# A change to a kernel

A Trainium2 kernel in Tile. Each change is traced through the code before it is run; then its result is given, and at the end why.

## The inputs

From the reference program:

~~~python
kernel_name = 'mk_adaln_attn_ffn_d2_seqx_r4_6bc801'
~~~

The reference program's inputs, by name, type and shape:

~~~text
x: float32 [2, 1024, 256]
itok_B_0_6: int32 [2]
itok_B_0_7: int32 [2]
itok_Sx32_0_1023: int32 [1024, 32]
condB_uprev: float32 [2]
itok_B_0_8: int32 [2]
mask_SxS_bk0: bool [1024, 1024]
mask_Sx32_bk1: bool [1024, 32]
L0_cond_down_w: float32 [8, 256, 128]
L0_cond_down_b: float32 [8, 128]
L0_cond_up_w: float32 [8, 128, 256]
L0_cond_up_b: float32 [8, 256]
L0_cond_ln_g: float32 [8, 256]
L0_cond_ln_b: float32 [8, 256]
L0_attn_key: float32 [4, 256, 256]
L0_attn_value: float32 [4, 256, 256]
L0_attn_time_maa_x: float32 [256]
L0_attn_time_maa_w: float32 [256]
L0_attn_time_maa_k: float32 [256]
L0_attn_time_maa_v: float32 [256]
L0_attn_time_maa_r: float32 [256]
L0_attn_time_maa_w1: float32 [256, 128]
L0_attn_time_maa_w2: float32 [4, 32, 256]
L0_attn_time_decay: float32 [256]
L0_attn_time_decay_w1: float32 [256, 64]
L0_attn_time_decay_w2: float32 [64, 256]
L0_attn_time_faaaa: float32 [4, 64]
L0_attn_W_r: float32 [256, 256]
L0_attn_W_k: float32 [256, 256]
L0_attn_W_v: float32 [256, 256]
L0_attn_W_o: float32 [256, 256]
L0_attn_ln_w: float32 [256]
L0_attn_ln_b: float32 [256]
L0_cond2_W1: float32 [256, 1024]
L0_cond2_b1: float32 [1024]
L0_cond2_W2: float32 [1024, 192]
L0_cond2_b2: float32 [192]
L0_cond2_We: float32 [8, 1024, 64]
L0_cond2_be: float32 [8, 64]
L0_ffn_Wg: float32 [256, 8]
L0_ffn_W1: float32 [8, 256, 1024]
L0_ffn_b1: float32 [8, 1024]
L0_ffn_W2: float32 [8, 1024, 256]
L0_ffn_b2: float32 [8, 256]
L1_cond_Wq: float32 [256, 256]
L1_cond_bq: float32 [256]
L1_cond_Wk: float32 [256, 256]
L1_cond_bk: float32 [256]
L1_cond_Wv: float32 [256, 256]
L1_cond_bv: float32 [256]
L1_cond_Wo: float32 [256, 256]
L1_cond_bo: float32 [256]
L1_attn_Wq: float32 [256, 16, 64]
L1_attn_Wk: float32 [256, 16, 64]
L1_attn_Wv: float32 [256, 16, 64]
L1_attn_Wo: float32 [16, 64, 256]
L1_cond2_W1: float32 [10, 256, 64]
L1_cond2_b1: float32 [10, 64]
L1_cond2_W2: float32 [10, 64, 256]
L1_cond2_b2: float32 [10, 256]
L1_cond2_gamma: float32 [10, 256]
L1_cond2_beta: float32 [10, 256]
L1_ffn_W_r: float32 [256, 256]
L1_ffn_W_k: float32 [256, 256]
L1_ffn_W_v: float32 [256, 256]
L1_ffn_mu_r: float32 [256]
L1_ffn_mu_k: float32 [256]
~~~

## The kernel

This version passes the check below. Parts that the changes do not touch are left out, as marked.

~~~python
from contextlib import ExitStack
import concourse.bass as bass
import concourse.tile as tile
from concourse import mybir
from concourse.ap import dram_disjoint_views
from concourse.masks import make_identity
from concourse._compat import with_exitstack
F32 = mybir.dt.float32
I32 = mybir.dt.int32
U8 = mybir.dt.uint8
AF = mybir.ActivationFunctionType
ALU = mybir.AluOpType
AX = mybir.AxisListType
PSUM = bass.MemoryType.PSUM
DRAM = bass.MemoryType.DRAM
P = 128
B = 2
S = 1024
T = B * S
C = 256
CK = 512
NCK = T // CK
NBLK = T // P
E = 8
CAP = 512
NSLOT = E * CAP
NEAR = 256
BIG = 1.0e30
VEC_W = dict(
    maa_x=2, maa_w=2, maa_k=2, maa_v=2, maa_r=2, td=2, u=2, lnw=2, lnb=2,
    c2b1=8, c2b2=2, mb1=64, bq=2, bk=2, odd=2, bv=2, bo=2, mur=2, muk=2,
)
VEC_AT = {}
_at = 0
for _n, _w in VEC_W.items():
    VEC_AT[_n] = (_at, _at + _w)
    _at += _w
NVEC = _at
def cols(widths):
    at, out = 0, {}
    for n, w in widths:
# ... lines 42 to 53 stand in the diff
    def vec(self, name, i=0, n=1):
        a, _ = VEC_AT[name]
        return self.vecs[:, a + i : a + i + n]
def staggered(items, *steps):
    for i in range(len(items) + len(steps) - 1):
        for j, step in enumerate(steps):
            if 0 <= i - j < len(items):
                step(items[i - j])
def part(t, table, name, c=None):
    a, b = table[name]
    v = t[:, a:b]
    return v if c is None else v.rearrange("p (c n) -> p c n", c=c)
def setup(k, ctx):
    nc, tc, ins = k.nc, k.tc, k.ins
# ... lines 68 to 79 stand in the diff
    nc.vector.memset(k.avg, 1.0 / C)
    k.avg64 = cp.tile([P, P], F32, name="avg64")
    nc.vector.memset(k.avg64, 0.0)
    for h in range(2):
        nc.vector.memset(k.avg64[64 * h : 64 * h + 64, 64 * h : 64 * h + 64], 1.0 / 64)
    k.ones = cp.tile([P, P], F32, name="ones")
    nc.vector.memset(k.ones, 1.0)
    k.eps = {}
# ... lines 88 to 97 stand in the diff
def load_cond2_0(k, pool):
    nc, ins = k.nc, k.ins
    k.c2w1 = pool.tile([P, 2, 1024], F32, name="c2w1")
    nc.sync.dma_start(out=k.c2w1, in_=ins["c2w1"])
    k.c2w2, k.c2b2 = [], []
    for b in range(B):
        i = nc.sync.value_load(ins["ids"][0:1, 2 + b : 3 + b], min_val=0, max_val=7)
        w = pool.tile([P, 8, C], F32, name=f"c2w2_{b}")
        nc.sync.dma_start(out=w[:, :, 0:192], in_=ins["c2w2"])
        nc.sync.dma_start(out=w[:, :, 192:256], in_=ins["c2we"][bass.ds(i, 1)].rearrange("o p k f -> p (o k) f"))
        v = pool.tile([P, 2], F32, name=f"c2b2_{b}")
        nc.vector.tensor_copy(v[:, 0:1], k.vec("c2b2", 0))
        nc.vector.tensor_copy(v[0:64, 1:2], k.vec("c2b2", 1)[0:64])
        nc.sync.dma_start(out=v[64:128, 1:2], in_=ins["c2be"][bass.ds(i, 1)].rearrange("o p f -> p (o f)"))
        k.c2w2.append(w)
        k.c2b2.append(v)
def load_late(k, pool):
    nc, ins = k.nc, k.ins
    k.wf = pool.tile([P, NWF], F32, name="wf")
    nc.sync.dma_start(out=k.wf, in_=ins["wf"])
    k.d2 = []
    for b in range(B):
        i = nc.sync.value_load(ins["ids"][0:1, 4 + b : 5 + b], min_val=0, max_val=9)
# ... lines 121 to 209 stand in the diff
        k.nc.vector.tensor_copy(q[:, :, 0:1], it["prev"]["q"][:, :, CK : CK + 1])
    else:
        k.nc.vector.memset(q[:, :, 0:1], 0.0)
    yield from adapter_steps(k, sp, pp, x, it["ch"], q[:, :, 1:], tables, names, hid)
def together(order, **steps):
    for i in order:
        if i in steps:
            next(steps[i])
def tmix_in(k, x, r, kk, w, v):
    nc, tc = k.nc, k.tc
    wa = k.wa
    w1 = part(wa, WA, "w1", 2)
    W = {n: part(wa, WA, n, 2) for n in "rkv"}
    dw1 = part(wa, WA, "dw1", 2)
    w2 = part(wa, WA, "w2")
    dw2 = part(wa, WA, "dw2")
    with (
        tiles(tc, name="mxs", bufs=1) as sp,
# ... lines 228 to 233 stand in the diff
            return adapted(k, sp, ap, x, it, (k.d0, D0), ("wd", "wu", "bd", "bu"), P)
        def mix(it):
            cur = it["q"][:, :, 1:]
            xx = sp.tile([P, 2, CK], F32, name="xx", bufs=2)
            nc.vector.tensor_sub(xx, it["q"][:, :, 0:CK], cur)
            xm = sp.tile([P, 2, CK], F32, name="xm")
            for c in range(2):
                nc.vector.scalar_tensor_tensor(
                    xm[:, c, :], xx[:, c, :], k.vec("maa_x", c), cur[:, c, :], ALU.mult, ALU.add
                )
            pm = ap.tile([P, CK], F32, name="pa")
            for c in range(2):
                nc.tensor.matmul(pm, lhsT=w1[:, c, :], rhs=xm[:, c, :], start=c == 0, stop=c == 1)
            m = sp.tile([P, CK], F32, name="m")
            nc.scalar.activation(m, pm, AF.Tanh)
            mixed = it["mixed"] = {n: sp.tile([P, 2, CK], F32, name=f"x{n}", bufs=2) for n in "wkvr"}
            yield
            for c in range(2):
                pf = [bank(f) for f in range(4)]
                for f in range(4):
                    fs = slice(f * 32, f * 32 + 32)
                    nc.tensor.matmul(pf[f], lhsT=w2[fs, c * P : (c + 1) * P], rhs=m[fs, :], start=True, stop=True)
                for f, n in enumerate("wkvr"):
                    t = mixed[n][:, c, :]
                    nc.vector.scalar_tensor_tensor(t, pf[f], k.vec(f"maa_{n}", c), xx[:, c, :], ALU.add, ALU.mult)
                    nc.gpsimd.tensor_add(t, t, cur[:, c, :])
                yield
        def project(it):
            b, l0 = it["ch"] // 2, (it["ch"] % 2) * CK
# ... lines 263 to 271 stand in the diff
                    pr = bank(at + c)
                    for i in range(2):
                        nc.tensor.matmul(
                            pr, lhsT=W[n][:, i, c * P : (c + 1) * P], rhs=mixed[n][:, i, :], start=i == 0, stop=i == 1
# ... lines 276 to 286 stand in the diff
                pv = bank(2 + j // 2, (P, 2, C))
                for jj in range(2):
                    for i in range(2):
                        nc.tensor.matmul(
                            pv[:, jj, :],
                            lhsT=mixed["v"][:, i, (j + jj) * P : (j + jj + 1) * P],
                            rhs=W["v"][:, i, :],
                            start=i == 0,
                            stop=i == 1,
                        )
                blk = (b * S + l0) // P + j
                nc.scalar.copy(v[:, blk : blk + 2, :], pv)
                yield
        its = [dict(ch=ch) for ch in range(NCK)]
        for i in range(NCK + 2):
            steps = {}
            for n, at, step in (("a", i, adapt), ("m", i - 1, mix), ("p", i - 2, project)):
# ... lines 304 to 310 stand in the diff
    M = NC - 1
    H = P // 2
    halves = [slice(i * H, i * H + H) for i in range(2)]
    with (
        tiles(tc, name="wka", bufs=1) as ap,
        tiles(tc, name="wks", bufs=2) as sp,
        tiles(tc, name="wkp", bufs=1, space=PSUM) as pp,
        tiles(tc, name="wkq", bufs=1, space=PSUM) as qp,
    ):
        eye = ap.tile([P, H], F32, name="eye")
        nc.vector.tensor_add(eye, k.ident[:, 0:H], k.ident[:, H:P])
        A = [ap.tile([P, 2, 2, NC, P], F32, name=f"A{b}") for b in range(B)]
        tot = [w[b].rearrange("p c t -> p (c t)") for b in range(B)]
        for b in range(B):
            nc.gpsimd.memset(A[b][halves[1], :, :, :, H:P].rearrange("p a c n t -> p (a c n) t"), 0.0)
        def scores(b, rr, take):
            ps = [pp.tile([P, 2, NC, H], F32, name=f"sc{par}") for par in range(2)]
            for c in range(2):
                for ck in range(NC):
                    for half in range(2):
                        ts = slice(ck * P + half * H, ck * P + (half + 1) * H)
                        for par in range(2):
                            nc.tensor.matmul(
                                ps[par][halves[half], c, ck, :],
                                lhsT=kk[b][halves[par], c, ts],
                                rhs=rr[halves[par], c, ts],
# ... lines 337 to 341 left out
        def decay(b, l):
# ... lines 343 to 345 left out
            kv = kk[b].rearrange("p c (n two h) -> p (c n) two h", two=2, h=h)
            rv = r[b].rearrange("p c (n two h) -> p (c n) two h", two=2, h=h)
            nc.gpsimd.tensor_mul(kv[:, :, 0, :], kv[:, :, 0, :], t2[:, :, 1].unsqueeze(2).to_broadcast([P, n, h]))
            nc.vector.tensor_mul(rv[:, :, 1, :], rv[:, :, 1, :], t2[:, :, 0].unsqueeze(2).to_broadcast([P, n, h]))
# ... lines 350 to 352 left out
        def last(b):
            ps = [pp.tile([P, 2, NC, H], F32, name=f"sc{par}") for par in range(2)]
            for c in range(2):
                for ck in range(NC):
                    for par in range(2):
                        nc.tensor.matmul(
                            ps[par][halves[0], c, ck, :],
                            lhsT=kk[b][halves[par], c, ck * P : ck * P + H],
# ... lines 361 to 370 left out
        def states(b):
            kt = sp.tile([P, NC, C], F32, name="ru")
            for n in range(0, M, 2):
                e = min(n + 2, M)
                pk = qp.tile([P, 2, C], F32, name="pk")
                for ck in range(n, e):
                    for c in range(2):
                        nc.tensor.transpose(
                            pk[:, ck - n, c * P : (c + 1) * P], kk[b][:, c, ck * P : (ck + 1) * P], k.ident
                        )
                nc.scalar.copy(kt[:, n:e, :], pk[:, 0 : e - n, :])
            td = sp.tile([P, 2, H, M], F32, name="td")
            nc.gpsimd.memset(td, 0.0)
            nc.vector.tensor_copy(
                td[:, :, :, 1:M],
                tot[b].rearrange("p (c n) -> p c n", c=2)[:, :, 1:M].unsqueeze(2).to_broadcast([P, 2, H, M - 1]),
            )
            pd = sp.tile([P, S], F32, name="tot0")[:, 0 : 2 * H * M].rearrange("p (c j n) -> p c j n", c=2, j=H)
            for c in range(2):
# ... lines 390 to 400 left out
                nc.scalar.copy(pd[:, c], pu[:, 0:M, :].rearrange("p n j -> p j n"))
            st = sp.tile([P, 2, H, M], F32, name="st")
            flat = [t.rearrange("p c j n -> p (c j n)") for t in (st, td, pd)]
            nc.vector.tensor_tensor_scan(flat[0], flat[1], flat[2], 0.0, ALU.mult, ALU.add)
            return st
        def output(b, st):
            for n in range(0, NC, 2):
                py = [qp.tile([P, 2, 2, 2, H], F32, name=f"py{half}") for half in range(2)]
                for c in range(2):
                    for i in range(2):
                        ck = n + i
                        for par in range(2):
                            o = c * P + par * H
                            for half, hs in enumerate(halves):
                                nc.tensor.matmul(
                                    py[half][halves[par], c, i].rearrange("p a t -> p (a t)"),
                                    lhsT=v[hs, b * NC + ck, o : o + H],
                                    rhs=A[b][hs, par, c, ck, :],
# ... lines 419 to 422 left out
                        for own in range(2 if ck else 0):
                            for half, hs in enumerate(halves):
                                at = half if own == 0 else 1 - half
                                nc.tensor.matmul(
                                    py[half][hs, c, i, own],
                                    lhsT=st[hs, c, :, ck - 1],
                                    rhs=r[b][hs, c, ck * P + at * H : ck * P + (at + 1) * H],
# ... lines 430 to 434 left out
                for a in range(2):
                    t = sp.tile([P, 2, 2, H], F32, name="half")
                    nc.scalar.copy(t, py[0][:, :, :, a])
                    nc.vector.tensor_add(yv[:, :, :, a], t, py[1][:, :, :, 1 - a])
        for b in range(B):
            ru = sp.tile([P, 2, S], F32, name="ru")
            for c in range(2):
                nc.scalar.activation(ru[:, c, :], r[b][:, c, :], AF.Copy, scale=k.vec("u", c))
            scores(b, ru, lambda d, ps: nc.vector.tensor_mul(d, ps, eye.unsqueeze(1).to_broadcast([P, 2 * NC, H])))
        for l in range(6):
            h = 1 << l
            for b in range(B):
                def take(d, ps):
                    dv, pv = (t.rearrange("p g (n two h) -> p g n two h", two=2, h=h)[:, :, :, 1, :] for t in (d, ps))
                    m = k.lvl[:, l].rearrange("p g (n h) -> p g n h", h=h)
                    nc.vector.copy_predicated(dv, m, pv)
                scores(b, r[b], take)
                decay(b, l)
        for b in range(B):
            last(b)
        for b in range(B):
            output(b, states(b))
def tmix_out(k, y, x):
    nc, tc = k.nc, k.tc
    wo = part(k.wa, WA, "o", 2)
    with tiles(tc, name="gos", bufs=2) as sp, tiles(tc, name="gop", bufs=2, space=PSUM) as pp:
        for ch in range(NCK):
            ts = slice(ch * CK, (ch + 1) * CK)
            yn = sp.tile([P, 2, CK], F32, name="yn")
            def emit(c, d, rr):
# ... lines 465 to 472 stand in the diff
                    nc.tensor.matmul(
                        po, lhsT=wo[:, i, c * P : (c + 1) * P], rhs=yn[:, i, :], start=i == 0, stop=i == 1
                    )
                nc.vector.tensor_add(x[:, c, ts], x[:, c, ts], po)
C2CK = [(0, 4), (4, 4), (8, 4), (12, 3), (15, 1)]
def cond2_0(k, x, o, choose, place):
    nc, tc = k.nc, k.tc
    with (
        tiles(tc, name="c2s", bufs=2) as sp,
        tiles(tc, name="c2p", bufs=3, space=PSUM) as pp,
        tiles(tc, name="c2q", bufs=2, space=PSUM) as qp,
    ):
        end = len(C2CK) - 1
        for ch, (b0, nb) in enumerate(C2CK):
            b = b0 * P // S
            n = nb * P
            ts = slice(b0 * P, b0 * P + n)
            h = sp.tile([P, 8, CK], F32, name="h")
            for m in range(8):
                ph = pp.tile([P, CK], F32, name="ph")
                for c in range(2):
                    nc.tensor.matmul(
                        ph[:, 0:n], lhsT=k.c2w1[:, c, m * P : (m + 1) * P], rhs=x[:, c, ts], start=c == 0, stop=c == 1
                    )
                nc.scalar.activation(h[:, m, 0:n], ph[:, 0:n], AF.Gelu, bias=k.vec("c2b1", m))
            if 0 < ch < end:
                place(ch - 1)
            for c in range(2):
# ... lines 501 to 509 left out
                nc.vector.tensor_scalar_add(o[:, c, ts], po[:, 0:n], k.c2b2[b][:, c : c + 1])
# ... lines 511 to 514 left out
def to_tokens(k, pp, src, blk, name):
    nc = k.nc
    pt = pp.tile([P, C], F32, name=name)
    for c in range(2):
        nc.tensor.transpose(pt[:, c * P : (c + 1) * P], src[:, c, blk * P : (blk + 1) * P], k.ident)
    return pt
class Route:
    def __init__(self, k, c2, xs, rp, rt, pp, qp):
        nc = k.nc
        self.k, self.c2, self.rp, self.rt, self.pp, self.qp = k, c2, rp, rt, pp, qp
        nb = CK // P
        self.rows = dram_disjoint_views(xs[:], 2 * NBLK)
        self.ct = rt.tile([P, NBLK, C], F32, name="ct")
        self.L = rt.tile([P, NBLK, E], F32, name="L")
        self.top = rt.tile([P, NBLK], F32, name="top")
        self.oh = [rt.tile([P, n, 2, E], F32, name=f"oh{ch}") for ch, (_, n) in enumerate(C2CK)]
        self.cum = rt.tile([P, NBLK, E], F32, name="cum")
        self.at = rt.tile([P, NBLK, 2], F32, name="at")
# ... lines 533 to 541 left out
        def iota(name, shape, pattern, base, channel):
            t = rt.tile(shape, F32, name=name)
# ... lines 544 to 548 left out
        self.base = [
            iota("base0", [P, nb, E], [[0, nb], [CAP, E]], -1, 0),
            iota("base1", [P, nb, E], [[0, nb], [CAP, E]], NSLOT + CAP, 0),
        ]
        self.own = iota("own", [P, NBLK, 2], [[-P, NBLK], [-T, 2]], -2 * NSLOT, -1)
        self.slot = iota("slot", [P, CAP // P], [[P, CAP // P]], 0, 1)
    def choose(self, ch):
        k = self.k
        nc = k.nc
        wg = part(k.wf, WF, "g", 2)
        b0, nb = C2CK[ch]
        N3 = [P, nb, E]
        bs = slice(b0, b0 + nb)
        pl = self.pp.tile([P, CK // P, E], F32, name="pl")[:, 0:nb]
        for j in range(nb):
            t0 = (b0 + j) * P
            for c in range(2):
                nc.tensor.matmul(
                    pl[:, j, :], lhsT=self.c2[:, c, t0 : t0 + P], rhs=wg[:, c, :], start=c == 0, stop=c == 1
# ... lines 568 to 572 left out
        for kk in range(2):
            if kk == 0:
# ... lines 575 to 577 left out
            nc.vector.reduce_max(mx, left, axis=AX.X)
            cand = self.rt.tile([P, CK // P, E], F32, name="cand", bufs=2)[:, 0:nb]
            nc.vector.tensor_tensor(cand, left, mx.unsqueeze(2).to_broadcast(N3), ALU.is_equal)
            nc.vector.scalar_tensor_tensor(cand, cand, -16.0, self.ie[:, 0:nb], ALU.mult, ALU.add)
            first = self.rt.tile([P, CK // P], F32, name="first", bufs=2)[:, 0:nb]
            nc.vector.tensor_reduce(first, cand, axis=AX.X, op=ALU.min)
            o = self.oh[ch][:, :, kk]
            nc.vector.tensor_tensor(o, cand, first.unsqueeze(2).to_broadcast(N3), ALU.is_equal)
            if kk == 0:
                left = self.rt.tile([P, CK // P, E], F32, name="left", bufs=2)[:, 0:nb]
                nc.vector.scalar_tensor_tensor(left, o, -BIG, L, ALU.mult, ALU.add)
    def place(self, ch):
        k = self.k
        nc = k.nc
        b0, nb = C2CK[ch]
        bs = slice(b0, b0 + nb)
# ... lines 594 to 598 left out
        for j, (j0, r) in enumerate(terms):
            n = nb - j0
            nc.tensor.matmul(
                cum[:, j0:], lhsT=k.ones, rhs=r.to_broadcast([P, n, 2, E]), start=False, stop=j == len(terms) - 1,
# ... lines 603 to 605 left out
        nc.vector.scalar_tensor_tensor(keep, cum, float(CAP), oh, ALU.is_le, ALU.mult)
# ... lines 607 to 610 left out
        at, kept = self.at[:, bs], self.kept[:, bs]
        nc.vector.reduce_sum(kept, keep, axis=AX.X)
        nc.vector.reduce_sum(at, slot, axis=AX.X)
# ... lines 614 to 616 left out
        for kk in range(2):
# ... lines 618 to 656 left out
        nc.vector.reduce_sum(den, ex, axis=AX.X)
# ... lines 658 to 663 left out
        for kk in range(2):
# ... lines 665 to 674 left out
        for ch, (b0, nb) in enumerate(C2CK):
# ... lines 676 to 680 left out
        for kk in range(2):
# ... lines 682 to 687 left out
def load_counts(k, pool):
    nc, ins = k.nc, k.ins
    k.idx = pool.tile([P, 8, 32], F32, name="idx")
    with tiles(k.tc, name="ldc", bufs=1) as lp:
# ... lines 692 to 714 left out
def load_expert(k, wp, e):
    nc, ins = k.nc, k.ins
    w1 = wp.tile([P, 2, 1024], F32, name="w1")
    nc.sync.dma_start(out=w1, in_=ins["mw1"][e])
    w2 = wp.tile([P, 8, C], F32, name="w2")
    nc.sync.dma_start(out=w2, in_=ins["mw2"][e])
    return w1, w2
def moe(k, xs, ys, wp, loaded):
    nc, tc, ins = k.nc, k.tc, k.ins
    with (
        tiles(tc, name="mos", bufs=2) as sp,
        tiles(tc, name="moc", bufs=1) as cp,
        tiles(tc, name="mop", bufs=2, space=PSUM) as pp,
    ):
        b2 = cp.tile([P, E * C], F32, name="b2")
        nc.sync.dma_start(out=b2, in_=ins["mb2"].to_broadcast([P, E * C]))
        for e in range(E):
            w1, w2 = loaded[e]
# ... lines 733 to 765 left out
def combine(k, x, ys):
    nc, tc = k.nc, k.tc
    with tiles(tc, name="mog", bufs=4) as gp, tiles(tc, name="moq", bufs=2, space=PSUM) as pp:
        for b4 in range(NCK):
# ... lines 770 to 788 left out
            for c in range(2):
                ts = slice(b4 * CK, (b4 + 1) * CK)
                nc.vector.tensor_add(x[:, c, ts], x[:, c, ts], po[c])
def load_cond1(k, pool):
    nc, ins = k.nc, k.ins
# ... lines 794 to 804 left out
    nc.scalar.activation(lam, u, AF.Exp, scale=-5.0)
    nc.vector.tensor_scalar_mul(lam, lam, 10.0)
    k.sel = pool.tile([P, B], F32, name="sel")
# ... lines 808 to 818 left out
    with tiles(k.tc, name="farp", bufs=1, space=PSUM) as pp:
# ... lines 820 to 822 left out
def cond1_project(k, x, b, pp, qT, kT, v, keys):
# ... lines 824 to 827 left out
    for t0 in range(0, S, CK):
# ... lines 829 to 851 left out
    for j in range(0, keys // P, 2):
        pv = pp.tile([P, 2, C], F32, name="pv")
        for jj in range(2):
            t0 = b * S + (j + jj) * P
# ... lines 856 to 863 left out
def cond1_divide(k, sp, tp, aU, aT, qs):
# ... lines 865 to 874 left out
    def back():
        pb = tp.tile([P, 4, P], F32, name="pa")
# ... lines 877 to 882 left out
def cond1_output(k, b, o, aT, pp, name):
    nc = k.nc
    wo = part(k.w1c, W1C, "o", 2)
    def step(half, c):
        ts = slice(b * S + half * CK, b * S + (half + 1) * CK)
# ... lines 888 to 893 left out
def cond1_near(k, x, o, ys):
    nc, tc = k.nc, k.tc
    nkb = NEAR // P
    with tiles(tc, name="l1r", bufs=2) as rp:
        its = []
        with tiles(tc, name="l1a", bufs=2, space=PSUM) as pp:
# ... lines 900 to 910 left out
        ):
# ... lines 912 to 925 left out
            def weights(it, half):
                b, q0, g = it["at"]
                for i in (2 * half, 2 * half + 1):
                    pe = sp.tile([P, 2, NEAR], F32, name="pe", bufs=10)
                    for j in range(2):
                        nm = sp.tile([P, 1], F32, name="nm", bufs=4)
# ... lines 932 to 999 left out
    with tiles(tc, name="l1r", bufs=1) as rp:
# ... lines 1001 to 1004 left out
        with tiles(tc, name="l1a", bufs=4, space=PSUM) as pp:
# ... lines 1006 to 1012 left out
        with tiles(tc, name="l1o", bufs=4, space=PSUM) as pp:
            for step in cond1_output(k, b, o, aT, pp, "po"):
                step()
def cond1_heads(k, b, qT, kT, v, aT, sp, pp, tp):
    nc, ins = k.nc, k.ins
    state = {}
    def scores(it):
# ... lines 1020 to 1025 left out
            t = state["bias", qb] = sp.tile([P, S], F32, name="bias")
# ... lines 1027 to 1042 left out
        for i in range(2):
            pe = sp.tile([P, S], F32, name="pe", bufs=4)
            nm = sp.tile([P, 1], F32, name="nm")
# ... lines 1046 to 1099 left out
def attn1(k, ci, x):
# ... lines 1101 to 1105 left out
    with tiles(tc, name="a1r", bufs=1) as rp, tiles(tc, name="a1s", bufs=2) as sp:
# ... lines 1107 to 1132 left out
        for b in range(B):
# ... lines 1134 to 1143 left out
            with tiles(tc, name="a1a", bufs=3, space=PSUM) as pp:
                for m in range(8):
                    ms = slice(m * P, (m + 1) * P)
                    for half in range(2):
                        ts = slice(b * S + half * CK, b * S + (half + 1) * CK)
# ... lines 1149 to 1158 left out
                for half in range(2):
                    hs = slice(half * CK, (half + 1) * CK)
                    for j in range(NB):
                        pv = pp.tile([P, CK], F32, name="pv")
                        t0 = b * S + j * P
                        for c in range(2):
                            nc.tensor.matmul(
                                pv, lhsT=ci[:, c, t0 : t0 + P], rhs=wv[:, c, hs], start=c == 0, stop=c == 1
# ... lines 1167 to 1171 left out
                    pv = pp.tile([P, CK], F32, name="pv")
                    for c in range(2):
                        nc.tensor.matmul(pv[0:G], lhsT=g[:, c, :], rhs=wv[:, c, hs], start=c == 0, stop=c == 1)
                    nc.vector.tensor_copy(sv[0:G, hs], pv[0:G])
# ... lines 1176 to 1180 left out
def attn1_heads(k, b, x, ci, kT, v, sk, sv, masks, rp, sp, pp, yp):
# ... lines 1182 to 1187 left out
    rows = {}
# ... lines 1189 to 1194 left out
    def queries(n):
# ... lines 1196 to 1208 left out
        rows["qT", n // 2] = qT
    def scores(it):
        n, m = it["at"]
# ... lines 1212 to 1216 left out
        hps = [slice(64 * i, 64 * i + 64) for i in range(2)]
        at = 0 if inner(n) else P
        pes4 = it["pe"] = [pes[(it["no"] * 4 + i) % 8] for i in range(4)]
        for pair in range(2):
            ps = pp.tile([P, 2, CK], F32, name="ps")
            den = sp.tile([P, 2], F32, name="den", bufs=4)
            qs = [rows["qT", n // 2][hp, m + pair, (n % 2) * P : (n % 2 + 1) * P] for hp in hps]
            for i, hp in enumerate(hps):
                keys = kT[hp, m + pair, k0 : k0 + 3 * P - at]
                nc.tensor.matmul(ps[:, i, at : 3 * P], lhsT=qs[i], rhs=keys, start=True, stop=True)
# ... lines 1227 to 1230 left out
            for i in range(2):
                nm = sp.tile([P, 1], F32, name="nm", bufs=6)
                pe = pes4[2 * pair + i][:, 0:W]
                nc.vector.tensor_tensor_reduce(
# ... lines 1235 to 1239 left out
                    op0=ALU.add,
                    op1=ALU.min,
                    accum_out=nm,
                )
                nc.scalar.activation(pe, pe, AF.Exp, bias=nm, scale=-1.0, accum_out=den[:, i : i + 1])
            rd = sp.tile([P, 2], F32, name="rd", bufs=3)
            nc.vector.reciprocal(rd, den)
# ... lines 1247 to 1249 left out
    def turn(it):
        n, m = it["at"]
        pt = [yp.tile([P, 4, P], F32, name=f"pt{j}") for j in range(3)]
        for h in range(4):
            for j in range(3):
                nc.tensor.transpose(pt[j][:, h, :], it["pe"][h][:, j * P : (j + 1) * P], k.ident)
        ptt = it["pt"] = sp.tile([P, 4, 4, P], F32, name="ptt")
        nc.scalar.copy(ptt[:, 0], pt[0])
        if inner(n):
            for i in range(2):
                nc.vector.tensor_mul(ptt[:, 1 + i], pt[1], tri[:, i : i + 1, :].to_broadcast([P, 4, P]))
# ... lines 1261 to 1263 left out
    def values(it):
        n, m = it["at"]
# ... lines 1266 to 1270 left out
        if m % 4 == 0:
            rows["py"] = yp.tile([P, 4, P], F32, name="py")
        py = rows["py"]
        for pair in range(2):
            for j, keys in blocks:
                for i in range(2):
                    hs = slice((2 * (m + pair) + i) * 64, (2 * (m + pair) + i) * 64 + 64)
                    nc.tensor.matmul(
                        py[64 * i : 64 * i + 64, (m + pair) % 4, :],
                        lhsT=keys[:, hs],
# ... lines 1281 to 1285 left out
        if m % 4 == 3:
            if n % 2 == 0 and m == 3:
                rows["yT"] = rp.tile([P, 8, 2 * P], F32, name="yT")
            ns = slice((n % 2) * P, (n % 2 + 1) * P)
            nc.scalar.copy(rows["yT"][:, m - 3 : m + 1, ns], py)
        if m == 7 and n % 2 == 1:
            output(n)
    def output(n):
        yT = rows["yT"]
        ts = slice(b * S + (n - 1) * P, b * S + (n + 1) * P)
# ... lines 1296 to 1301 left out
        nc.vector.tensor_add(x[:, :, ts], x[:, :, ts], po[:, :, 0 : 2 * P])
    items = [dict(at=(n, m)) for n in range(NB) for m in range(0, 8, 2)]
    for i, it in enumerate(items):
        it["no"] = i
    staggered(items, scores, turn, values)
def ffn1(k, x, out):
    nc, tc = k.nc, k.tc
    wr, wk, wv = (part(k.wf, WF, n, 2) for n in "rkv")
    with (
        tiles(tc, name="f1s", bufs=2) as sp,
# ... lines 1312 to 1317 stand in the diff
            ch = it["ch"]
            cur, prev = it["q"][:, :, 1:], it["q"][:, :, 0:CK]
            df = sp.tile([P, 2, CK], F32, name="df")
            nc.vector.tensor_sub(df, cur, prev)
            mix = {n: sp.tile([P, 2, CK], F32, name=f"x{n}") for n in "rk"}
            def mixed(n):
                for c in range(2):
                    nc.vector.scalar_tensor_tensor(
                        mix[n][:, c, :], df[:, c, :], k.vec(f"mu{n}", c), prev[:, c, :], ALU.mult, ALU.add
                    )
            def tokens(l, w, j0):
                t = pp.tile([P, 2, C], F32, name="f")
                for j in range(2):
                    js = slice((j0 + j) * P, (j0 + j + 1) * P)
# ... lines 1332 to 1334 left out
            mixed("k")
            ka = sp.tile([P, 2, CK], F32, name="ka")
            for c in range(2):
# ... lines 1338 to 1342 left out
                nc.scalar.activation(ka[:, c, :], pk, AF.Relu)
            nc.gpsimd.tensor_mul(ka, ka, ka)
            yield
            mixed("r")
            o = sp.tile([P, 4, C], F32, name="o")
            for j in range(0, 4, 2):
                nc.scalar.activation(o[:, j : j + 2, :], tokens(mix["r"], wr, j), AF.Sigmoid)
                yield
            for j in range(0, 4, 2):
                px = pp.tile([P, 2, C], F32, name="f")
                for jj in range(2):
                    t0 = (ch * 4 + j + jj) * P
                    for c in range(2):
                        nc.tensor.transpose(px[:, jj, c * P : (c + 1) * P], x[:, c, t0 : t0 + P], k.ident)
                yield
                oj = o[:, j : j + 2, :]
                nc.vector.tensor_mul(oj, oj, tokens(ka, wv, j))
                nc.vector.tensor_add(oj, oj, px)
                t0 = (ch * 4 + j) * P
                nc.sync.dma_start(out=out[t0 : t0 + 2 * P, :].rearrange("(j p) f -> p j f", p=P), in_=oj)
                yield
        its = [dict(ch=ch) for ch in range(NCK)]
        for i in range(NCK + 1):
            steps = {}
            for n, at, step in (("a", i, adapt), ("f", i - 1, ffn)):
# ... lines 1368 to 1374 stand in the diff
    k.nc, k.tc, k.ins = tc.nc, tc, ins
    nc = tc.nc
    dp = ctx.enter_context(tc.tile_pool(name="dram", bufs=1, space=DRAM))
    xs = dp.tile([2 * NSLOT + 2 * T, C], F32, name="xs")
    ys = dp.tile([NSLOT, C], F32, name="ys")
    xp = ctx.enter_context(tiles(tc, name="xres", bufs=1))
    x = xp.tile([P, 2, T], F32, name="x")
    xv = ins["xT"].rearrange("(c p) t -> p c t", p=P)
    setup(k, ctx)
    for ch in range(NCK):
        ts = slice(ch * CK, (ch + 1) * CK)
# ... lines 1386 to 1404 stand in the diff
                tmix_out(k, y, x)
    with tiles(tc, name="c", bufs=1) as cp:
        c2 = cp.tile([P, 2, T], F32, name="c2")
        with tiles(tc, name="cnt", bufs=1) as np_:
            load_counts(k, np_)
            load_cond1(k, np_)
            with tiles(tc, name="mor", bufs=1, side="right") as rp:
                with tiles(tc, name="mow", bufs=2, side="right") as ep:
                    with tiles(tc, name="mort", bufs=1, side="right") as rt:
                        with (
                            tiles(tc, name="w2", bufs=1) as wp,
                            tiles(tc, name="rtp", bufs=1, space=PSUM) as pp,
                        ):
                            load_cond2_0(k, wp)
                            loaded = [load_expert(k, ep, e) for e in range(2)]
                            route = Route(k, c2, xs, rp, rt, pp, pp)
                            cond2_0(k, x, c2, route.choose, route.place)
                            route.finish()
                    moe(k, xs, ys, ep, loaded)
                cond1_near(k, x, c2, ys)
            for b in range(B):
                far = nc.values_load(k.far[0:1, b : b + 1], min_val=0, max_val=2 * P)
                with tc.If(far > 0):
                    cond1_any(k, x, c2, b)
        with tiles(tc, name="w3", bufs=1) as wp:
            load_attn1(k, wp)
            attn1(k, c2, x)
    ffn1(k, x, out)
def layout(inputs):
    import numpy as np
    a = {n: np.asarray(v) for n, v in inputs.items()}
    f32 = np.float32
    def pm(w):
        c = w.shape[0] // P
# ... lines 1439 to 1446 stand in the diff
    odd = np.stack([(np.arange(P) // 16) % 2 == par for par in range(2)], 1).astype(f32)
    vecs = dict(
        maa_x=pv(a["L0_attn_time_maa_x"]), maa_w=pv(a["L0_attn_time_maa_w"]), maa_k=pv(a["L0_attn_time_maa_k"]),
        maa_v=pv(a["L0_attn_time_maa_v"]), maa_r=pv(a["L0_attn_time_maa_r"]), td=pv(a["L0_attn_time_decay"]),
        u=pv(a["L0_attn_time_faaaa"].reshape(-1)), lnw=pv(a["L0_attn_ln_w"]), lnb=pv(a["L0_attn_ln_b"]),
        c2b1=pv(a["L0_cond2_b1"]), c2b2=pv(np.concatenate([a["L0_cond2_b2"], np.zeros(64, f32)])),
        mb1=a["L0_ffn_b1"].reshape(64, P).T, bq=pv(a["L1_cond_bq"]), odd=odd,
        bk=pv(a["L1_cond_bk"]), bv=pv(quads(a["L1_cond_bv"])), bo=pv(a["L1_cond_bo"]), mur=pv(a["L1_ffn_mu_r"]), muk=pv(a["L1_ffn_mu_k"]),
# ... lines 1455 to 1462 stand in the diff
        o=pm(quads(a["L1_cond_Wo"].T)),
    )
    w1a = {n: pm(a[f"L1_attn_W{n}"].reshape(C, 1024)) for n in "qkv"}
    w1a["o"] = pm(a["L1_attn_Wo"].reshape(1024, C))
    wf = dict(r=pm(a["L1_ffn_W_r"].T), k=pm(a["L1_ffn_W_k"].T), v=pm(a["L1_ffn_W_v"].T), g=pm(a["L0_ffn_Wg"]))
    d0 = [
        dict(
            wd=pm(a["L0_cond_down_w"][i]), wu=a["L0_cond_up_w"][i], bd=pv(a["L0_cond_down_b"][i]),
            bu=pv(a["L0_cond_up_b"][i]), g=pv(a["L0_cond_ln_g"][i]), b=pv(a["L0_cond_ln_b"][i]),
        )
        for i in range(8)
# ... lines 1474 to 1480 stand in the diff
    ]
    def pack(parts, table):
        return np.concatenate([parts[n] for n in table], -1)
    s = np.arange(P)[:, None] % 64
    lvl = []
    for h in 1 << np.arange(6):
        t = np.arange(64).reshape(-1, 2, h)[:, 1].reshape(1, -1)
        lvl.append(((s // h) % 2 == 0) & (t // h == s // h + 1))
    lvl = np.stack(lvl, 1)
    out = dict(
        xT=a["x"].reshape(T, C).T,
        ids=np.concatenate([a["itok_B_0_6"], a["itok_B_0_7"], a["itok_B_0_8"]])[None, :],
        vecs=pack(vecs, VEC_AT), wa=pack(wa, WA), w1c=pack(w1c, W1C), w1a=pack(w1a, W1A), wf=pack(wf, WF),
        d0=np.stack([pack(d, D0) for d in d0]), d2=np.stack([pack(d, D2) for d in d2]),
        lvl=lvl,
        c2w1=pm(a["L0_cond2_W1"]).reshape(P, 2, 1024), c2w2=pm(a["L0_cond2_W2"]).reshape(P, 8, 192),
        c2we=np.stack([pm(w) for w in a["L0_cond2_We"]]).reshape(8, P, 8, 64), c2be=a["L0_cond2_be"][:, :, None],
        mw1=np.stack([pm(w) for w in a["L0_ffn_W1"]]).reshape(E, P, 2, 1024),
        mw2=np.stack([pm(w) for w in a["L0_ffn_W2"]]).reshape(E, P, 8, C),
        mb2=a["L0_ffn_b2"].reshape(1, E * C),
# ... lines 1501 to 1503 left out
    return {n: np.ascontiguousarray(v) for n, v in out.items()}
def kernel(**inputs):
    import concourse.bacc as bacc
    from concourse.bass_utils import run_bass_kernel_spmd
    nc = bacc.Bacc("TRN2", target_bir_lowering=False, num_devices=1)
    arrays = {f"in_{n}": v for n, v in layout(inputs).items()}
    ins = {
        n[3:]: nc.dram_tensor(n, v.shape, mybir.dt.from_np(v.dtype), kind="ExternalInput").ap()
        for n, v in arrays.items()
    }
    out = nc.dram_tensor("out_x", (T, C), F32, kind="ExternalOutput").ap()
    with tile.TileContext(nc) as tc:
        program(tc, ins, out)
    r = run_bass_kernel_spmd(nc, [arrays], core_ids=[0])
    return r.results[0]["out_x"].reshape(B, S, C)
~~~

## The check

Each version is built for the chip and then run in the instruction-level simulator with its race detector on. The run must end, and the outputs must be finite and agree with the reference within bounds. A version can fail by a data race, a semaphore race, a deadlock, NaN or inf, wrong values, a read of memory that it has not written, or a refusal by the build. The simulator fills memory that was never written with NaN and refuses most reads of bytes that still belong to an earlier tile. Tile gives a tile its slot at its first write; tiles of one tag take their slots in the order in which the code first writes them, while other ready work may be reordered; a deadlock over slots is found when the kernel is built.

## Change 1, to the kernel above

~~~diff
--- before.py
+++ after.py
@@ -42,12 +42,12 @@
         out[n] = (at, at + w)
         at += w
     return out, at
-WA, NWA = cols([("w1", 256), ("r", 512), ("k", 512), ("v", 512), ("o", 512), ("dw1", 128), ("w2", 256), ("dw2", 256)])
+WA, NWA = cols([("w1", 256), ("r", 512), ("k", 512), ("v", 512), ("o", 512), ("dw1", 256), ("w2", 256), ("dw2", 256)])
 W1C, NW1C = cols([("q", 512), ("k", 512), ("v", 512), ("o", 512)])
 W1A, NW1A = cols([("q", 2048), ("k", 2048), ("v", 2048), ("o", 2048)])
 WF, NWF = cols([("r", 512), ("k", 512), ("v", 512), ("g", 16)])
 D0, ND0 = cols([("wd", 256), ("wu", 256), ("bd", 1), ("bu", 2), ("g", 2), ("b", 2)])
-D2, ND2 = cols([("w1", 128), ("w2", 256), ("b1", 1), ("b2", 2), ("g", 2), ("b", 2)])
+D2, ND2 = cols([("w1", 256), ("w2", 256), ("b1", 1), ("b2", 2), ("g", 2), ("b", 2)])
 def tiles(tc, **how):
     return tc.tile_pool(reuse_waits="tile", **how)
 class Ctx:
@@ -68,12 +68,6 @@
     cp = ctx.enter_context(tiles(tc, name="const", bufs=1))
     k.vecs = cp.tile([P, NVEC], F32, name="vecs")
     nc.sync.dma_start(out=k.vecs, in_=ins["vecs"])
-    k.d0 = []
-    for b in range(B):
-        i = nc.sync.value_load(ins["ids"][0:1, b : b + 1], min_val=0, max_val=7)
-        t = cp.tile([P, ND0], F32, name=f"d0_{b}")
-        nc.sync.dma_start(out=t, in_=ins["d0"][bass.ds(i, 1)].rearrange("o p f -> p (o f)"))
-        k.d0.append(t)
     k.ident = cp.tile([P, P], F32, name="ident")
     make_identity(nc, k.ident)
     k.avg = cp.tile([P, P], F32, name="avg")
@@ -88,10 +82,18 @@
     for n, e in (("ln", 1e-5), ("gn", 0.00064)):
         k.eps[n] = cp.tile([P, 1], F32, name=f"eps_{n}")
         nc.vector.memset(k.eps[n], e)
-def load_attn0(k, pool):
+def load_adapter0(k, pool):
+    nc, ins = k.nc, k.ins
+    k.d0 = []
+    for b in range(B):
+        i = nc.sync.value_load(ins["ids"][0:1, b : b + 1], min_val=0, max_val=7)
+        t = pool.tile([P, ND0], F32, name=f"d0_{b}")
+        nc.sync.dma_start(out=t, in_=ins["d0"][bass.ds(i, 1)].rearrange("o p f -> p (o f)"))
+        k.d0.append(t)
+def load_attn0(k, pool, raw):
     k.wa = pool.tile([P, NWA], F32, name="wa")
     k.nc.sync.dma_start(out=k.wa, in_=k.ins["wa"])
-    lvl = pool.tile([P, 6, P // 4], U8, name="lvl")
+    lvl = raw.tile([P, 6, P // 4], U8, name="lvl")
     k.nc.sync.dma_start(out=lvl, in_=k.ins["lvl"])
     k.lvl = pool.tile([P, 6, 2 * S // P, P // 4], U8, name="lvls")
     k.nc.gpsimd.tensor_copy(k.lvl, lvl.unsqueeze(2).to_broadcast([P, 6, 2 * S // P, P // 4]))
@@ -121,89 +123,102 @@
         t = pool.tile([P, ND2], F32, name=f"d2_{b}")
         nc.sync.dma_start(out=t, in_=ins["d2"][bass.ds(i, 1)].rearrange("o p f -> p (o f)"))
         k.d2.append(t)
-def norm_steps(k, sp, pp, y, groups, eps, emit, tags, bufs, nd="nd"):
+def norm_chunk(k, sp, pp, y, emit):
     nc = k.nc
-    one = groups == 1
-    avg = k.avg if one else k.avg64
-    d = sp.tile([P, 2, CK], F32, name=nd) if nd else y
-    if one:
-        pm = pp.tile([P, CK], F32, name=tags[0], bufs=bufs)
-        for c in range(2):
-            nc.tensor.matmul(pm, lhsT=avg, rhs=y[:, c, :], start=c == 0, stop=c == 1)
-        for c in range(2):
-            nc.vector.tensor_sub(d[:, c, :], y[:, c, :], pm)
-    else:
-        for c in range(2):
-            pm = pp.tile([P, CK], F32, name=tags[0], bufs=bufs)
-            nc.tensor.matmul(pm, lhsT=avg, rhs=y[:, c, :], start=True, stop=True)
-            nc.vector.tensor_sub(d[:, c, :], y[:, c, :], pm)
+    d = sp.tile([P, 2, CK], F32, name="nd")
+    for c in range(2):
+        pm = pp.tile([P, CK], F32, name="nm")
+        nc.tensor.matmul(pm, lhsT=k.avg64, rhs=y[:, c, :], start=True, stop=True)
+        nc.vector.tensor_sub(d[:, c, :], y[:, c, :], pm)
     sq = sp.tile([P, 2, CK], F32, name="nsq")
     nc.scalar.activation(sq, d, AF.Square)
-    yield
     nb = CK // P
-    if one:
-        pv = pp.tile([P, nb], F32, name=tags[1])
+    pv = pp.tile([P, nb * 4], F32, name="nv")
+    sel = k.avg64.rearrange("p (g j) -> p g j", g=2)[:, :, 0]
+    for j in range(nb):
+        for c in range(2):
+            at = (j * 2 + c) * 2
+            nc.tensor.matmul(pv[:, at : at + 2], lhsT=sq[:, c, j * P : (j + 1) * P], rhs=sel, start=True, stop=True)
+    std = sp.tile([P, nb * 4], F32, name="nstd")
+    nc.scalar.activation(std, pv, AF.Sqrt, bias=k.eps["gn"])
+    rs = sp.tile([P, nb * 4], F32, name="nrs")
+    nc.vector.reciprocal(rs, std)
+    for c in range(2):
+        pb = pp.tile([P, CK], F32, name="nb")
         for j in range(nb):
-            for c in range(2):
-                nc.tensor.matmul(
-                    pv[:, j : j + 1], lhsT=sq[:, c, j * P : (j + 1) * P], rhs=avg[:, 0:1], start=c == 0, stop=c == 1
-                )
-        n = nb
-    else:
-        pv = pp.tile([P, nb * 4], F32, name=tags[1])
-        sel = avg.rearrange("p (g j) -> p g j", g=2)[:, :, 0]
-        for j in range(nb):
-            for c in range(2):
-                at = (j * 2 + c) * 2
-                nc.tensor.matmul(
-                    pv[:, at : at + 2], lhsT=sq[:, c, j * P : (j + 1) * P], rhs=sel, start=True, stop=True
-                )
-        n = nb * 4
-    std = sp.tile([P, n], F32, name="nstd")
-    nc.scalar.activation(std, pv, AF.Sqrt, bias=eps)
-    rs = sp.tile([P, n], F32, name="nrs")
-    nc.vector.reciprocal(rs, std)
-    yield
-    pb = None
-    for c in range(2):
-        if pb is None or not one:
-            pb = pp.tile([P, CK], F32, name=tags[2], bufs=bufs)
-            for j in range(nb):
-                if one:
-                    l = rs[:, j : j + 1].to_broadcast([P, P])
-                else:
-                    l = sp.tile([P, P], F32, name="nl")
-                    at = (j * 2 + c) * 2
-                    nc.vector.tensor_copy(
-                        l.rearrange("p (g j) -> p g j", g=2), rs[:, at : at + 2].unsqueeze(2).to_broadcast([P, 2, 64])
-                    )
-                nc.tensor.matmul(pb[:, j * P : (j + 1) * P], lhsT=l, rhs=k.ident, start=True, stop=True)
+            l = sp.tile([P, P], F32, name="nl")
+            at = (j * 2 + c) * 2
+            nc.vector.tensor_copy(
+                l.rearrange("p (g j) -> p g j", g=2), rs[:, at : at + 2].unsqueeze(2).to_broadcast([P, 2, 64])
+            )
+            nc.tensor.matmul(pb[:, j * P : (j + 1) * P], lhsT=l, rhs=k.ident, start=True, stop=True)
         emit(c, d[:, c, :], pb)
-    yield
+def centre_weights(k, sp, pp, packed, table, n_wu, n_bu):
+    nc = k.nc
+    for t in packed:
+        wu, bu = (part(t, table, n) for n in (n_wu, n_bu))
+        m = sp.tile([P, 2], F32, name="cwm")
+        nc.vector.reduce_sum(m[:, 0:1], wu, axis=AX.X)
+        nc.vector.tensor_scalar_mul(m[:, 0:1], m[:, 0:1], 1.0 / C)
+        nc.vector.tensor_scalar(wu, wu, m[:, 0:1], None, ALU.subtract)
+        pb = pp.tile([P, CK], F32, name="nv")
+        for c in range(2):
+            nc.tensor.matmul(pb[:, 0:1], lhsT=k.avg, rhs=bu[:, c : c + 1], start=c == 0, stop=c == 1)
+        nc.vector.tensor_copy(m[:, 1:2], pb[:, 0:1])
+        nc.vector.tensor_scalar(bu, bu, m[:, 1:2], None, ALU.subtract)
 def adapter_steps(k, sp, pp, x, ch, dst, tables, names, hid):
     nc = k.nc
     packed, table = tables
     n_wd, n_wu, n_bd, n_bu = names
     b, t0 = ch // 2, ch * CK
+    ts = slice(t0, t0 + CK)
+    nb = CK // P
     wd = part(packed[b], table, n_wd, 2)
     wu, bd, bu, g, bb = (part(packed[b], table, n) for n in (n_wu, n_bd, n_bu, "g", "b"))
+    both = sp.tile([P, CK], F32, name="both")
+    nc.gpsimd.tensor_add(both, x[:, 0, ts], x[:, 1, ts])
     pz = pp.tile([P, CK], F32, name="ad", bufs=2)
     for c in range(2):
-        nc.tensor.matmul(pz[0:hid], lhsT=wd[:, c, :], rhs=x[:, c, t0 : t0 + CK], start=c == 0, stop=c == 1)
+        nc.tensor.matmul(pz, lhsT=wd[:, c, :], rhs=x[:, c, ts], start=c == 0, stop=c == 1)
     z = sp.tile([P, CK], F32, name="z")
-    nc.scalar.activation(z[0:hid], pz[0:hid], AF.Relu, bias=bd[0:hid])
-    yield
+    nc.scalar.activation(z, pz, AF.Relu, bias=bd)
+    pm = pp.tile([P, CK], F32, name="ad", bufs=2)
+    nc.tensor.matmul(pm, lhsT=k.avg, rhs=both, start=True, stop=True)
     y = sp.tile([P, 2, CK], F32, name="y")
     for c in range(2):
-        py = pp.tile([P, CK], F32, name="ad", bufs=2)
-        nc.tensor.matmul(py, lhsT=wu[0:hid, c * P : (c + 1) * P], rhs=z[0:hid], start=True, stop=True)
-        nc.vector.scalar_tensor_tensor(y[:, c, :], py, bu[:, c : c + 1], x[:, c, t0 : t0 + CK], ALU.add, ALU.add)
+        nc.vector.tensor_sub(y[:, c, :], x[:, c, ts], pm)
     yield
-    def emit(c, d, r):
+    py = [pp.tile([P, CK], F32, name="ad", bufs=2) for c in range(2)]
+    for c in range(2):
+        hs = slice(0, hid) if hid == P else slice(c * hid, (c + 1) * hid)
+        nc.tensor.matmul(py[c], lhsT=wu[hs, c * P : (c + 1) * P], rhs=z[hs], start=True, stop=True)
+    for c in range(2):
+        nc.vector.scalar_tensor_tensor(y[:, c, :], py[c], bu[:, c : c + 1], y[:, c, :], ALU.add, ALU.add)
+    sq = sp.tile([P, 2, CK], F32, name="nsq")
+    nc.scalar.activation(sq, y, AF.Square)
+    both = sp.tile([P, CK], F32, name="both")
+    nc.gpsimd.tensor_add(both, sq[:, 0, :], sq[:, 1, :])
+    yield
+    pv = pp.tile([P, nb], F32, name="nv")
+    for j in range(nb):
+        nc.tensor.matmul(
+            pv[:, j : j + 1], lhsT=both[:, j * P : (j + 1) * P], rhs=k.avg[:, 0:1], start=True, stop=True
+        )
+    std = sp.tile([P, nb], F32, name="nstd")
+    nc.scalar.activation(std, pv, AF.Sqrt, bias=k.eps["ln"])
+    rs = sp.tile([P, nb], F32, name="nrs")
+    nc.vector.reciprocal(rs, std)
+    yield
+    pb = pp.tile([P, CK], F32, name="ad", bufs=2)
+    for j in range(nb):
+        nc.tensor.matmul(
+            pb[:, j * P : (j + 1) * P], lhsT=rs[:, j : j + 1].to_broadcast([P, P]), rhs=k.ident, start=True, stop=True
+        )
+    for c in range(2):
         t = sp.tile([P, CK], F32, name="t")
-        nc.vector.scalar_tensor_tensor(t, d, g[:, c : c + 1], r, ALU.mult, ALU.mult)
+        nc.vector.scalar_tensor_tensor(t, y[:, c, :], g[:, c : c + 1], pb, ALU.mult, ALU.mult)
         nc.scalar.activation(dst[:, c, :], t, AF.Identity, bias=bb[:, c : c + 1])
-    yield from norm_steps(k, sp, pp, y, 1, k.eps["ln"], emit, ("ad", "nv", "ad"), 2, nd=None)
+    yield
 def adapted(k, sp, pp, x, it, tables, names, hid):
     q = it["q"] = sp.tile([P, 2, CK + 1], F32, name="q", bufs=2)
     if it["ch"] % 2:
@@ -228,6 +243,7 @@
         tiles(tc, name="adp", bufs=1, space=PSUM) as ap,
         tiles(tc, name="mxp", bufs=1, space=PSUM) as pp,
     ):
+        centre_weights(k, sp, ap, k.d0, D0, "wu", "bu")
         def bank(i, shape=(P, CK)):
             return pp.tile(list(shape), F32, name=f"f{i}")
         def adapt(it):
@@ -263,9 +279,9 @@
             mixed = it["mixed"]
             pd = bank(0)
             for c in range(2):
-                nc.tensor.matmul(pd[0:64], lhsT=dw1[:, c, :], rhs=mixed["w"][:, c, :], start=c == 0, stop=c == 1)
+                nc.tensor.matmul(pd, lhsT=dw1[:, c, :], rhs=mixed["w"][:, c, :], start=c == 0, stop=c == 1)
             dd = sp.tile([P, CK], F32, name="dd")
-            nc.scalar.activation(dd[0:64], pd[0:64], AF.Tanh)
+            nc.scalar.activation(dd, pd, AF.Tanh)
             yield
             for n, dst, at, copy in (("k", kk, 1, nc.scalar.copy), ("r", r, 0, nc.vector.tensor_copy)):
                 for c in range(2):
@@ -276,11 +292,13 @@
                         )
                     copy(dst[b][:, c, l0 : l0 + CK], pr)
                     yield
-            for c in range(2):
-                pw = bank(c)
-                nc.tensor.matmul(pw, lhsT=dw2[0:64, c * P : (c + 1) * P], rhs=dd[0:64], start=True, stop=True)
+            pw = [bank(c) for c in range(2)]
+            for c in range(2):
+                hs = slice(64 * c, 64 * c + 64)
+                nc.tensor.matmul(pw[c], lhsT=dw2[hs, c * P : (c + 1) * P], rhs=dd[hs], start=True, stop=True)
+            for c in range(2):
                 e = sp.tile([P, CK], F32, name="ew", bufs=2)
-                nc.scalar.activation(e, pw, AF.Exp, bias=k.vec("td", c))
+                nc.scalar.activation(e, pw[c], AF.Exp, bias=k.vec("td", c))
                 nc.scalar.activation(w[b][:, c, l0 : l0 + CK], e, AF.Exp, scale=-1.0)
             yield
             for j in range(0, CK // P, 2):
@@ -304,7 +322,7 @@
                 if 0 <= at < NCK:
                     its[at]["prev"] = its[at - 1]
                     steps[n] = step(its[at])
-            together("apmpapamppaamppp", **steps)
+            together("apmpapmppaamppp", **steps)
 def wkv(k, r, kk, w, v, y):
     nc, tc = k.nc, k.tc
     NC = S // P
@@ -465,8 +483,7 @@
                 t = sp.tile([P, CK], F32, name="t")
                 nc.vector.scalar_tensor_tensor(t, d, k.vec("lnw", c), rr, ALU.mult, ALU.mult)
                 nc.scalar.activation(yn[:, c, :], t, AF.Identity, bias=k.vec("lnb", c))
-            for _ in norm_steps(k, sp, pp, y[:, :, ts], 2, k.eps["gn"], emit, ("nm", "nv", "nb"), 2):
-                pass
+            norm_chunk(k, sp, pp, y[:, :, ts], emit)
             for c in range(2):
                 po = pp.tile([P, CK], F32, name="pw")
                 for i in range(2):
@@ -1312,6 +1329,7 @@
         tiles(tc, name="adp", bufs=1, space=PSUM) as ap,
         tiles(tc, name="f1p", bufs=5, space=PSUM) as pp,
     ):
+        centre_weights(k, sp, ap, k.d2, D2, "w2", "b2")
         def adapt(it):
             return adapted(k, sp, ap, x, it, (k.d2, D2), ("w1", "w2", "b1", "b2"), 64)
         def ffn(it):
@@ -1368,7 +1386,7 @@
                 if 0 <= at < NCK:
                     its[at]["prev"] = its[at - 1]
                     steps[n] = step(its[at])
-            together("afafaffafaff", **steps)
+            together("afaffaffaff", **steps)
 @with_exitstack
 def program(ctx: ExitStack, tc: tile.TileContext, ins, out):
     k = Ctx()
@@ -1386,19 +1404,21 @@
         nc.scalar.dma_start(out=x[:, :, ts], in_=xv[:, :, ts])
     lp = ctx.enter_context(tiles(tc, name="late", bufs=1))
     with tiles(tc, name="w0", bufs=1) as wp:
-        load_attn0(k, wp)
+        load_adapter0(k, wp)
         with tiles(tc, name="rkwv", bufs=1) as ap:
             r, kk, w = ([ap.tile([P, 2, S], F32, name=f"{n}{b}") for b in range(B)] for n in "rkw")
             v = ap.tile([P, NBLK, C], F32, name="v")
-            load_late(k, lp)
-            z = wp.tile([P, C], F32, name="z")
-            nc.vector.memset(z, 0.0)
-            for i in range(2 * NSLOT // 1024):
-                nc.sync.dma_start(
-                    out=xs[i * 1024 : (i + 1) * 1024, :].rearrange("(p j) f -> p j f", p=P),
-                    in_=z.unsqueeze(1).to_broadcast([P, 8, C]),
-                )
-            tmix_in(k, x, r, kk, w, v)
+            with tiles(tc, name="zero", bufs=1) as zp:
+                load_attn0(k, wp, zp)
+                load_late(k, lp)
+                z = zp.tile([P, C], F32, name="z")
+                nc.vector.memset(z, 0.0)
+                for i in range(2 * NSLOT // 1024):
+                    nc.sync.dma_start(
+                        out=xs[i * 1024 : (i + 1) * 1024, :].rearrange("(p j) f -> p j f", p=P),
+                        in_=z.unsqueeze(1).to_broadcast([P, 8, C]),
+                    )
+                tmix_in(k, x, r, kk, w, v)
             with tiles(tc, name="y0", bufs=1) as yp:
                 y = yp.tile([P, 2, T], F32, name="y")
                 wkv(k, r, kk, w, v, y)
@@ -1439,8 +1459,8 @@
         return w.reshape(c, P, -1).transpose(1, 0, 2).reshape(P, -1)
     def pv(v):
         return v.reshape(-1, P).T
-    def rows(w):
-        return np.concatenate([w, np.zeros((P - w.shape[0], *w.shape[1:]), w.dtype)])
+    def twice(w, axis):
+        return np.concatenate([w, w], axis)
     def quads(w):
         w = w.reshape(2, 4, 2, 16, *w.shape[1:])
         return w.swapaxes(1, 2).reshape(256, *w.shape[4:])
@@ -1455,8 +1475,8 @@
     )
     wa = dict(
         w1=pm(a["L0_attn_time_maa_w1"]), r=pm(a["L0_attn_W_r"]), k=pm(a["L0_attn_W_k"]), v=pm(a["L0_attn_W_v"]),
-        o=pm(a["L0_attn_W_o"]), dw1=pm(a["L0_attn_time_decay_w1"]),
-        w2=a["L0_attn_time_maa_w2"].reshape(P, C), dw2=rows(a["L0_attn_time_decay_w2"]),
+        o=pm(a["L0_attn_W_o"]), dw1=pm(twice(a["L0_attn_time_decay_w1"], 1)),
+        w2=a["L0_attn_time_maa_w2"].reshape(P, C), dw2=twice(a["L0_attn_time_decay_w2"], 0),
     )
     w1c = dict(
         q=pm(a["L1_cond_Wq"].T), k=pm(a["L1_cond_Wk"].T), v=pm(quads(a["L1_cond_Wv"]).T),
@@ -1474,7 +1494,8 @@
     ]
     d2 = [
         dict(
-            w1=pm(a["L1_cond2_W1"][i]), w2=rows(a["L1_cond2_W2"][i]), b1=rows(a["L1_cond2_b1"][i][:, None]),
+            w1=pm(twice(a["L1_cond2_W1"][i], 1)), w2=twice(a["L1_cond2_W2"][i], 0),
+            b1=twice(a["L1_cond2_b1"][i][:, None], 0),
             b2=pv(a["L1_cond2_b2"][i]), g=pv(a["L1_cond2_gamma"][i]), b=pv(a["L1_cond2_beta"][i]),
         )
         for i in range(10)
~~~

### Trace

1. The diff, in order.
- `cols` tables: WA `dw1` 128→256 columns, D2 `w1` 128→256.
- `setup` loses the `d0` loads; `load_adapter0` makes them in pool `w0`. `load_attn0` puts raw `lvl` in a third pool.
- `norm_steps` becomes `norm_chunk` (PSUM tags nm, nv, nb). New `centre_weights` (SBUF `cwm`, PSUM `nv`). `adapter_steps` is rewritten with new SBUF tag `both`, and PSUM `ad` carrying pz, pm, py0, py1, pb.
- `tmix_in`: centring call, `pd`/`dd` over 128 partitions, `pw` as a list, schedule string with four `a`.
- `tmix_out`: plain call. `ffn1`: centring call and a new string.
- `program`: pool `zero` holds `lvl` and `z` around `tmix_in`.
- `layout`: `rows` becomes `twice`.

2. Host shapes. `twice(decay_w1, 1)` turns 64 columns into 128, and `pm` gives 2·128 = 256, which matches WA. `dw2` is 64+64 rows by 256. For D2, `w1` packs to 256, `w2` is [128, 256] and `b1` is [128, 1]. The sum is 256+256+1+2+2+2 = 519 columns, and the tile is sized by the computed `ND2`. Every printed use of `rows` in `layout` is replaced; lines 1501-1503 are left out.

3. Is the algebra of the adapter kept? Previously y = x + wuᵀz + bu, then the channel mean was subtracted. Now `tensor_sub(y, x, pm)` removes the mean of x: `both` = x0+x1, and `k.avg` is 1/256 over 128 rows, so pm is the mean over 256 channels on every partition. `centre_weights` removes from each row of `wu` its mean over the 256 output channels (`reduce_sum` over X, times 1/C), so wuᵀz has zero channel mean. For `bu`, two N=1 matmuls with `k.avg` accumulate c=0 and c=1 into `pb[:, 0:1]`, the mean on all partitions. y is therefore centred, and var = avg of `both` = sq0+sq1. `std` uses `k.eps["ln"]` as before, so the values agree up to rounding.

4. Could the centring be applied twice to one tile? It is called once in `tmix_in` over `k.d0` and once in `ffn1` over `k.d2`, and each list holds two separate tiles. Even a repeat would subtract about zero.

5. Duplicated hidden rows for hid=64: `wd` yields 128 rows of z, with rows 64-127 equal to 0-63. `hs` is 0:64 for c=0 and 64:128 for c=1, the same slice on `wu` and z, so K stays 64 and nothing is doubled. For hid=128 `hs` is 0:128 for both. The decay path does the same: `dw2[hs]` with `dd[hs]`, all 128 rows of `dd` written by `activation(dd, pd, AF.Tanh)`.

6. Can the two row tiles, now back to back, meet in one PSUM bank? The Trainium skill states that different row tiles may not write one PSUM bank at once. `py[0]` and `py[1]` are two live tiles of tag `ad`, and `pw[0]`, `pw[1]` are tags f0 and f1. These are separate banks.

7. Slots of `ad` (bufs=2) in first-write order. Chunk 0: pz s0, pm s1, py0 s0 after the Relu reads pz, py1 s1 after both `tensor_sub` read pm, pb s0 after the c=0 add reads py0. Chunk 1: pz s1 after the c=1 add, pm s0 after pb's two readers. Chunks 2 and 3 repeat the two patterns. Every release precedes in the code the write that needs it, so there is no cycle. The list `py` takes no slot at `tile()`.

8. `both` has one slot in `mxs`. The first is read by the pm matmul; the second is written after sq, which depends on y and so on pm; it is read by the four pv matmuls. Chunk 1's follows. This order is consistent. GpSimd touches only x, sq and `both`, all in SBUF, so its ban on PSUM is respected.

9. `pv[:, j:j+1]`, four matmuls with start=True in one bank: `first_mm` clears bits, not data, and none of the columns accumulates further. The values stay.

10. Schedules. Yields in `adapter_steps`: after y, after sq, after rs, at the end, so 4. "apmpapmppaamppp" holds a at 0, 4, 9, 10 (4), m at 2, 6, 11 (3) and eight p. `mix` yields 1+2 = 3; `project` yields 1+4+1+2 = 8. "afaffaffaff" has four a and seven f; `ffn` yields 1+2+4 = 7. At i=0 only `a` runs, four steps, and the fourth writes dst. At i=2, `mix` reads chunk 1's q, completed at i=1. At i=5 only `project(3)` runs. No StopIteration, and no unfinished chunk.

11. PSUM count: `tmix_in` has ad 2 + nv 1 + pa 1 + f0..f3 4 = 8 banks. The centring's [P, CK] `nv` fills one bank, as the smaller `nv` already did. `ffn1`: 2+1+5 = 8. `tmix_out`: nm, nv, nb, pw at 2 each = 8.

12. Space in `tmix_in`, per partition. mxs: q 8256, both 2048, z 2048, y 4096, nsq 4096, nstd and nrs 64, t 2048, xx 8192, xm 4096, m 2048, mixed 32768, dd 2048, ew 4096, cwm 32 = 75936. Add x 16384, const 2560, late 10368, w0 19520, zero 1216, rkwv 65536: 191520, below about 212992.

13. Space in `wkv`: change is `dw1` +512, two `d2` +1024, minus z 1024 and raw `lvl` 192, so +320 (the `d0` move is neutral). Printed tiles: x 16384, const 2560, late 10368, w0 19520, rkwv 65536, y0 16384, wka 33024, wks 2·(8192+3584+4096+3584+1024) = 40960, in all 204736. That leaves about 8100 bytes for the tiles of `decay`, whose allocation lines (343-345, 350-352) are left out. The total cannot be formed; growth is 320 bytes.

14. Lifetime of `zero`: raw `lvl` is read by the GpSimd copy into `k.lvl`, and z by the xs DMAs. `y0` may take those bytes after the pool closes; Tile makes a release that depends on all accessors, so the overwrite waits for those reads. `zp` opens after `ap` and closes before `yp`, in nested order.

15. Reads before writes: `load_adapter0` fills `k.d0` before `tmix_in`; `load_late` fills `k.d2` before `ffn1`; `k.avg` is set in `setup`. `norm_chunk` uses `k.eps["gn"]` and 16 columns of std and rs, computed from the 16 columns of pv, all written by the 8 pv matmuls of two columns each.

16. Forecast: no certain fault is met. The riskiest new access is the full-height z and `dd` split by halves, closed by `twice` on both operand sides and the `hs` slices. The remaining doubt is the 320 bytes in `wkv`. The version should pass.

Verdict before the run: it passes the check (chance of passing: 88 in 100).

### Result

The version passed the check. It also gave the right result on a Trainium2 chip.

## Why change 1 passed

A near version produced NaN or inf:

~~~text
output 0 (2, 1024, 256): relative error nan (under 2e-2 is asked for); farthest at (0, 256, 0): nan for 1.914447546005249; 262144 of 524288 elements are not finite
~~~

From that version to this one:

~~~diff
--- before.py
+++ after.py
@@ -1387,5 +1387,5 @@
                     its[at]["prev"] = its[at - 1]
                     steps[n] = step(its[at])
-            together("afaffafaff", **steps)
+            together("afaffaffaff", **steps)
 @with_exitstack
 def program(ctx: ExitStack, tc: tile.TileContext, ins, out):
~~~

The easiest place to break was the pairing of hand-written schedule strings with generator yields. `together` calls `next` once per letter, so each string must hold as many letters as the generator has segments.

The printed part of `ffn` yields 1 + 2 + 4 = 7 times. Segment 7 does the `j = 2` multiply and add, and the `dma_start` into `out`. The version's `"afaffaffaff"` has seven `f` and four `a`; the new `adapter_steps` yields four times.

The near version's `"afaffafaff"` has four `a` but only six `f`. Each chunk's generator stops after its second `px` transposes, so the second output DMA is never issued. With `t0 = (ch * 4 + j) * P`, chunk 0 leaves tokens 256 to 511 unwritten; over four chunks that is 1024 tokens × 256 = 262144 elements. The message reports exactly that count of 524288, and (0, 256, 0) is the first missing element. The NaN is the simulator's fill of memory never written.

The deciding rule is in the code: a `next` that is never called leaves its instructions out, and where nothing but the output depends on them the build does not complain; only the check of the outputs does. What a chip would return in those rows is not shown.

The trace in hindsight. Step 10 decided it: it counted "four a and seven f" against "4" and "7" yields, exactly the line on which the near version fails. The byte totals 191520, 204736 and 320, the 519 columns and the bank counts of 8 recount correctly. Step 10 assumed no yield in the left-out part of `ffn`; the message agrees with seven segments. Step 13 rested on left-out tiles of `decay`, and the pass settles that the added 320 bytes fit. Step 16 named the split halves as the riskiest access, though the yield count was the tighter place.

To carry over. When generators are stepped by a hand-written string and a change alters their yields, count each letter against the yields and see what the last segment writes: one letter too few drops it silently.
